# A change to a kernel

A Trainium2 kernel in Tile for eight cores. Each change is traced through the code before it is run; then its result is given, and at the end why.

## The inputs

From the reference program:

~~~python
kernel_name = 'mk_adaln_ffn_d1_seqx_r4_3d3f42'
~~~

The reference program's inputs, by name, type and shape, before any split over the cores:

~~~text
x: bfloat16 [64, 64, 256]
cond_256: bfloat16 [64, 64]
L0_cond_rms_w: bfloat16 [256]
L0_cond_wg_W: bfloat16 [256, 8]
L0_cond_wg_b: bfloat16 [8]
L0_cond_gg_W: bfloat16 [64, 8]
L0_cond_gg_b: bfloat16 [8]
L0_cond_W1: bfloat16 [8, 256, 512]
L0_cond_b1: bfloat16 [8, 512]
L0_cond_W2: bfloat16 [8, 512, 512]
L0_cond_b2: bfloat16 [8, 512]
L0_cond_W3: bfloat16 [8, 512, 256]
L0_cond_b3: bfloat16 [8, 256]
L0_ffn_weight: bfloat16 [256, 256]
L0_ffn_bias: bfloat16 [256]
~~~

## The kernel

This version passes the check below.

~~~python
from concourse import bass, mybir
from concourse.libnrt import PhysicalAddress, get_dma_mask_from_physical, logical_to_physical_core_id
F32 = mybir.dt.float32
BF16 = mybir.dt.bfloat16
FP16 = mybir.dt.float16
U32 = mybir.dt.uint32
I32 = mybir.dt.int32
ACT = mybir.ActivationFunctionType
OP = mybir.AluOpType
AX = mybir.AxisListType
ENG = mybir.EngineType
GROUPS = [list(range(8))]
MAGIC = 1536.0
CAP = 256
CHUNK = 128
def input_shard_spec():
    ax = ("core_a", "core_b", "hbm")
    return {"x": (ax, None, None), "cond_256": (ax, None)}
def kernel(tc, ins, outs):
    nc = tc.nc
    out = outs[0]
    x, cond = ins["x"], ins["cond_256"]
    E = 8
    V, S, T, G, D = nc.vector, nc.scalar, nc.tensor, nc.gpsimd, nc.sync
    with (
        tc.sbuf_pool(name="const", bufs=1) as const,
        tc.sbuf_pool(name="act", bufs=2) as actp,
        tc.psum_pool(name="pacc", bufs=1) as pacc,
        tc.psum_pool(name="ps", bufs=6) as ps,
    ):
        def ptile(shape, dt, name):
            return ps.tile(shape, dt, name=name, tag="ps")
        xk = const.tile([128, 4, 256], BF16, name="xk")
        wg = const.tile([128, 2, 8], BF16, name="wg")
        rw = const.tile([128, 2], BF16, name="rw")
        condb = const.tile([8, 64], BF16, name="condb")
        gg = const.tile([66, 8], BF16, name="gg")
        b12 = const.tile([16, 512], BF16, name="b12")
        b3b = const.tile([8, 256], BF16, name="b3b")
        fw = const.tile([128, 2, 256], BF16, name="fw")
        fb = const.tile([128, 256], BF16, name="fb")
        W1a = const.tile([128, E, 2, 512], BF16, name="W1a")
        W2a = const.tile([128, E, 4, 512], BF16, name="W2a")
        W3a = const.tile([128, E, 4, 256], BF16, name="W3a")
        W1s, W2s, W3s = ([w[:, e] for e in range(E)] for w in (W1a, W2a, W3a))
        def load_expert(e):
            D.dma_start(out=W1s[e], in_=ins["L0_cond_W1"][e].rearrange("(p c) m -> p c m", c=2))
            D.dma_start(out=W2s[e], in_=ins["L0_cond_W2"][e].rearrange("(p c) m -> p c m", c=4))
            D.dma_start(out=W3s[e], in_=ins["L0_cond_W3"][e].rearrange("(p c) m -> p c m", c=4))
        with tc.manual_schedule(engines={ENG.SP}):
            D.dma_start(out=xk[:], in_=x[:, :, :].rearrange("b s h -> (b s) h").rearrange("(p t) h -> p t h", t=4))
            D.dma_start(out=wg[:], in_=ins["L0_cond_wg_W"][:, :].rearrange("(p c) e -> p c e", c=2))
            D.dma_start(out=rw[:], in_=ins["L0_cond_rms_w"][:].rearrange("(p c) -> p c", c=2))
            D.dma_start(out=condb[:], in_=cond[:, :])
            D.dma_start(out=gg[0:64, :], in_=ins["L0_cond_gg_W"][:, :])
            D.dma_start(out=b12[0:8, :], in_=ins["L0_cond_b1"][:, :])
            D.dma_start(out=b12[8:16, :], in_=ins["L0_cond_b2"][:, :])
            load_expert(0)
            D.dma_start(out=b3b[:], in_=ins["L0_cond_b3"][:, :])
            for e in range(1, E):
                load_expert(e)
                if e == 2:
                    D.dma_start(out=fw[:], in_=ins["L0_ffn_weight"][:, :].rearrange("(c p) k -> p c k", p=128))
                    D.dma_start(out=fb[:], in_=ins["L0_ffn_bias"][:].unsqueeze(0).broadcast_to([128, 256]))
        ident = const.tile([128, 128], BF16, name="ident")
        tri = const.tile([128, 128], BF16, name="tri")
        onesb = const.tile([128, 128], BF16, name="onesb")
        ones128 = const.tile([128, 128], F32, name="ones128")
        iot8 = const.tile([128, 4, 8], F32, name="iot8")
        iota512 = const.tile([128, 512], FP16, name="iota512")
        R = const.tile([128, 4, 8, 2], FP16, name="R")
        h2s = [const.tile([128, 4, CAP], BF16, name=f"h2_{i}") for i in range(2)]
        ys = [const.tile([128, 2, 256], BF16, name=f"y_{i}") for i in range(2)]
        eps = const.tile([128, 1], F32, name="eps")
        condT = const.tile([66, 8, 16], BF16, name="condT")
        identf = const.tile([128, 128], F32, name="identf")
        xb = const.tile([128, 4, 256], F32, name="xb")
        one1 = const.tile([1, 1], I32, name="one1")
        magic = const.tile([128, 1], F32, name="magic")
        negm = const.tile([1, 128], FP16, name="negm")
        pwarm = ptile([128, 128], F32, "pwarm")
        def warm(n):
            for _ in range(n):
                T.matmul(pwarm[:], lhsT=onesb[:], rhs=onesb[:], start=True, stop=True, skip_group_check=True)
        with tc.manual_schedule(engines={ENG.Pool, ENG.DVE, ENG.Activation, ENG.PE}):
            S.preload_act_table_set("natural_log_exp_and_others")
            G.memset(ident[:], 0.0)
            G.affine_select(out=ident[:], in_=ident[:], compare_op=OP.not_equal, fill=1.0, base=0,
                            pattern=[[-1, 128]], channel_multiplier=1)
            G.dma_start(out=gg[64:65, :], in_=ins["L0_cond_gg_b"][:].unsqueeze(0))
            G.dma_start(out=gg[65:66, :], in_=ins["L0_cond_wg_b"][:].unsqueeze(0))
            wgf = const.tile([128, 2, 8], F32, name="wgf")
            wghl = const.tile([128, 2, 16], BF16, name="wghl")
            G.tensor_tensor(wgf[:], wg[:], rw[:].unsqueeze(2).broadcast_to([128, 2, 8]), op=OP.mult)
            G.tensor_copy(wghl[:, :, 0:8], wgf[:])
            G.tensor_tensor(wghl[:, :, 8:16], wgf[:], wghl[:, :, 0:8], op=OP.subtract)
            G.memset(tri[:], 0.0)
            G.affine_select(out=tri[:], in_=tri[:], compare_op=OP.is_ge, fill=1.0, base=0,
                            pattern=[[-1, 128]], channel_multiplier=1)
            G.iota(iot8[:], pattern=[[0, 4], [1, 8]], base=0, channel_multiplier=0, allow_small_or_imprecise_dtypes=True)
            G.iota(iota512[:], pattern=[[1, 512]], base=1, channel_multiplier=0, allow_small_or_imprecise_dtypes=True)
            G.iota(R[:, :, :, 0], pattern=[[128, 4], [0, 8]], base=1, channel_multiplier=1, allow_small_or_imprecise_dtypes=True)
            V.memset(onesb[:], 1.0)
            V.memset(one1[:], 1)
            V.memset(eps[:], 1e-6)
            V.memset(magic[:], MAGIC)
            V.memset(negm[:], -MAGIC)
            V.memset(condT[64:66, :, :], 1.0)
            warm(22)
            for t_ in h2s + ys:
                V.memset(t_[:], 0.0)
            V.memset(ones128[:], 1.0)
            V.tensor_scalar(identf[:], ident[:], 1.0 / 127.0, None, op0=OP.mult)
            ssq = const.tile([128, 4], F32, name="ssq")
            junk = const.tile([128, 256], F32, name="junk")
            junk2 = const.tile([128, 256], F32, name="junk2")
            for t in range(2):
                S.activation(junk[:], xk[:, t, :], ACT.Square, accum_out=ssq[:, t:t + 1])
            for t in range(2, 4):
                V.scalar_tensor_tensor(junk2[:], xk[:, t, :], 1.0, xk[:, t, :], op0=OP.mult, op1=OP.mult, accum_out=ssq[:, t:t + 1])
            pts = [ptile([128, 512], BF16, "pst") for _ in range(2)]
            for c in range(2):
                for t in range(4):
                    T.transpose(pts[c][:, t * 128:(t + 1) * 128], xk[:, t, c::2], ident[:])
            pc = ptile([64, 8], BF16, "pc")
            warm(2)
            xT = const.tile([128, 2, 512], BF16, name="xT")
            for c in range(2):
                V.tensor_copy(xT[:, c, :], pts[c][:])
            rstd = const.tile([128, 4], F32, name="rstd")
            S.activation(rstd[:], ssq[:], ACT.Ln, bias=eps[:], scale=1.0 / 256.0)
            S.activation(rstd[:], rstd[:], ACT.Exp, scale=-0.5)
            pl = ptile([128, 4, 8], F32, "pl")
            for c in range(2):
                for t in range(4):
                    for h in range(2):
                        T.matmul(pl[:, t, :], lhsT=xT[:, c, t * 128:(t + 1) * 128], rhs=wghl[:, c, h * 8:h * 8 + 8],
                                 start=(t == 0 and c == 0 and h == 0), stop=(c == 1 and h == 1), skip_group_check=True)
                if c == 0:
                    warm(1)
                    T.transpose(pc[:], condb[:], ident[0:8, 0:8])
                    V.tensor_copy(condT[0:64, :, :], pc[:].unsqueeze(2).broadcast_to([64, 8, 16]))
            warm(2)
            pg = ptile([128, 8], F32, "pg")
            T.matmul(pg[:], lhsT=condT[:].rearrange("p a b -> p (a b)"), rhs=gg[:], start=True, stop=True)
            gen = const.tile([128, 8], F32, name="gen")
            S.copy(gen[:], pg[:])
            warm(2)
            pbb = ptile([128, 4, 16], BF16, "pbb")
            for c in range(4):
                T.transpose(pbb[:, c, :], b12[:, c::4], ident[0:16, 0:16])
            bb = const.tile([128, 4, 16], F32, name="bb")
            S.copy(bb[:], pbb[:])
            warm(21)
            lg = const.tile([128, 4, 8], F32, name="lg")
            for t in range(4):
                V.scalar_tensor_tensor(lg[:, t, :], pl[:, t, :], rstd[:, t:t + 1], gen[:], op0=OP.mult, op1=OP.add)
            top = const.tile([128, 4, 8], F32, name="top")
            topi = const.tile([128, 4, 8], U32, name="topi")
            for t in range(4):
                V.max(top[:, t, :], lg[:, t, :])
            for t in range(4):
                V.max_index(topi[:, t, :], top[:, t, :], lg[:, t, :])
            m0 = const.tile([128, 4, 8], F32, name="m0")
            m1 = const.tile([128, 4, 8], F32, name="m1")
            V.tensor_tensor(m0[:], iot8[:], topi[:, :, 0:1].broadcast_to([128, 4, 8]), op=OP.is_equal)
            V.tensor_tensor(m1[:], iot8[:], topi[:, :, 1:2].broadcast_to([128, 4, 8]), op=OP.is_equal)
            M = const.tile([128, 4, 8], BF16, name="M")
            V.tensor_tensor(M[:], m0[:], m1[:], op=OP.add)
            pp = ptile([128, 5, 8], F32, "pp")
            T.matmul(pp[:, 0:4, :], lhsT=tri[:], rhs=M[:], start=True, stop=False, skip_group_check=True)
            for k in range(4):
                nb = 4 - k
                T.matmul(pp[:, k + 1:5, :], lhsT=onesb[:], rhs=M[:, k:k + 1, :].broadcast_to([128, nb, 8]),
                         start=False, stop=(k == 3), skip_group_check=True)
            ex = const.tile([128, 4, 8], F32, name="ex")
            V.tensor_tensor(ex[:], top[:], top[:, :, 0:1].broadcast_to([128, 4, 8]), op=OP.subtract)
            S.activation(ex[:], ex[:], ACT.Exp)
            cnt = const.tile([1, 33], I32, name="cnt")
            late = const.tile([128, 4, 8], BF16, name="late")
            gt = const.tile([1, 8], F32, name="gt")
            nall = const.tile([1, 8], F32, name="nall")
            V.tensor_scalar(cnt[:, 0:8], pp[0:1, 4, :], 1.0, float(CAP), op0=OP.max, op1=OP.min)
            posm = const.tile([128, 4, 8], F32, name="posm")
            V.scalar_tensor_tensor(posm[:], pp[:, 0:4, :], 1.0, M[:], op0=OP.add, op1=OP.mult)
            V.tensor_scalar(late[:], pp[:, 0:4, :], 128.0, None, op0=OP.is_ge)
            warm(8)
            pn = ptile([1, 8], F32, "pn")
            V.tensor_copy(nall[:], pp[0:1, 4, :])
            G.tensor_scalar(gt[:], nall[:], 128.0, None, op0=OP.is_gt)
            G.tensor_scalar(cnt[:, 9:17], gt[:], 255.0, 1.0, op0=OP.mult, op1=OP.add)
        why = "counts of a 0/1 mask over 512 tokens, clamped above"
        _, (one_v,) = nc.values_load_multi_w_load_instructions(
            one1[0:1, 0:1], engines=[ENG.PE, ENG.Activation, ENG.DVE], min_val=1, max_val=1,
            skip_runtime_bounds_check_because="a constant")
        def shapes(eng, vals, base, mk):
            regs = [eng.shape_register(base + e) for e in range(E)]
            for h in range(2):
                eng.move_shape(regs[4 * h:4 * h + 4], [mk(v) for v in vals[4 * h:4 * h + 4]])
            return regs
        one = lambda v: [(1, v), (1, one_v), (1, one_v), (1, one_v)]
        back = lambda v: [(-1, v), (1, one_v), (1, one_v), (1, one_v)]
        two = lambda v: [(1, v), (CAP, 2), (1, one_v), (1, one_v)]
        pct = ptile([8, 512], BF16, "pct")
        cwT = const.tile([8, 512], BF16, name="cwT")
        cT = [pacc.tile([128, 512], F32, name=f"cT{hc}") for hc in range(2)]
        P = [None] * E
        xg = [None] * E
        gs = [None] * E
        pt_ = [None] * E
        tws = [None] * E
        def gen_P(e, *tts):
            if not tts or tts[0] == 0:
                P[e] = actp.tile([128, 4, CAP], BF16, name="P", bufs=3)
            for tt in tts or range(4):
                V.tensor_scalar(P[e][:, tt, :], iota512[:, 0:CAP], posm[:, tt, e:e + 1], None, op0=OP.is_equal)
        def gather(e):
            g = gs[e] = ptile([128, 2, CAP], F32, "g")
            for hc in range(2):
                for tt in range(4):
                    T.matmul(g[:, hc, :].shape_from_register(peA[e]), lhsT=xk[:, tt, hc::2],
                             rhs=P[e][:, tt, :].shape_from_register(peA[e]), start=(tt == 0), stop=(tt == 3))
        def gather_evac(e):
            g = gs[e]
            xg[e] = actp.tile([128, 2, CAP], BF16, name="xg")
            if e == 0:
                S.activation(xg[e][:, 0, :].shape_from_register(acA[e]), g[:, 0, :].shape_from_register(acA[e]), ACT.Copy)
                V.tensor_copy(xg[e][:, 1, :].shape_from_register(dvA[e]), g[:, 1, :].shape_from_register(dvA[e]))
            else:
                S.activation(xg[e][:].shape_from_register(acG[e]), g[:].shape_from_register(acG[e]), ACT.Copy)
        def tokw(e):
            tw = ptile([128, 2, 2], F32, "tw")
            for j in range(2):
                for tt in range(4):
                    T.matmul(tw[:, j, :], lhsT=P[e][:, tt, j * 128:(j + 1) * 128], rhs=R[:, tt, e, :],
                             start=(tt == 0), stop=(tt == 3))
            tws[e] = actp.tile([128, 2, 2], F32, name="tws")
            V.tensor_copy(tws[e][:], tw[:])
        def gen_PT(e):
            pt_[e] = actp.tile([128, 2, 512], BF16, name="ptw", bufs=3)
            V.tensor_scalar(pt_[e][:, 0, :], iota512[:], tws[e][:, 0, 0:1], tws[e][:, 0, 1:2], op0=OP.is_equal, op1=OP.mult)
            V.tensor_scalar(pt_[e][:, 1, ::-1].shape_from_register(dvC[e]), iota512[:, ::-1].shape_from_register(dvC[e]),
                            tws[e][:, 1, 0:1], tws[e][:, 1, 1:2], op0=OP.is_equal, op1=OP.mult)
        def evac_relu(e, dst, src, bias, m):
            if m % 2 == 0:
                S.activation(dst.shape_from_register(acA[e]), src.shape_from_register(acA[e]), ACT.Relu, bias=bias)
            else:
                V.tensor_scalar(dst.shape_from_register(dvA[e]), src.shape_from_register(dvA[e]), bias, 0.0, op0=OP.add, op1=OP.max)
        def l1(e, mid=None):
            h1 = actp.tile([128, 4, CAP], BF16, name="h1")
            for m in range(4):
                p1 = ptile([128, CAP], F32, "p1")
                for c in range(2):
                    T.matmul(p1[:].shape_from_register(peA[e]), lhsT=W1s[e][:, c, m::4],
                             rhs=xg[e][:, c, :].shape_from_register(peA[e]), start=(c == 0), stop=(c == 1))
                evac_relu(e, h1[:, m, :], p1[:], bb[:, m, e:e + 1], m)
                if mid and m == 1:
                    mid()
            return h1
        def l2(e, h1):
            h2 = h2s[e % 2]
            for m in range(4):
                p2 = ptile([128, CAP], F32, "p2")
                for c in range(4):
                    T.matmul(p2[:].shape_from_register(peA[e]), lhsT=W2s[e][:, c, m::4],
                             rhs=h1[:, c, :].shape_from_register(peA[e]), start=(c == 0), stop=(c == 3))
                evac_relu(e, h2[:, m, :], p2[:], bb[:, m, 8 + e:9 + e], m)
            return h2
        def l3(e, h2):
            y = ys[e % 2]
            for j in range(2):
                py = ptile([128, 256], F32, "py")
                for c in range(4):
                    o_, r_ = py[:], W3s[e][:, c, :]
                    if j:
                        o_, r_ = o_.shape_from_register(peL[e]), r_.shape_from_register(peL[e])
                    T.matmul(o_, lhsT=h2[:, c, j * 128:(j + 1) * 128], rhs=r_, start=(c == 0), stop=(c == 3))
                if j:
                    V.tensor_copy(y[:, j, :].shape_from_register(dvL[e]), py[:].shape_from_register(dvL[e]))
                else:
                    S.copy(y[:, j, :], py[:])
        def l3_last(e, h2):
            y = ys[e % 2]
            for hc in range(2):
                cs = slice(hc * 128, hc * 128 + 128)
                for j in range(2):
                    py = ptile([128, 128], F32, "py")
                    for c in range(4):
                        T.matmul(py[:], lhsT=h2[:, c, j * 128:(j + 1) * 128], rhs=W3s[e][:, c, cs], start=(c == 0), stop=(c == 3))
                    (V.tensor_copy if j else S.copy)(y[:, j, cs], py[:])
        def combine_half(e, hc):
            y = ys[e % 2]
            for j in range(2):
                o_ = cT[hc][:, ::-1] if j else cT[hc][:]
                reg = (peC1 if j else peC0)[e]
                T.matmul(o_.shape_from_register(reg), lhsT=y[:, j, hc * 128:(hc + 1) * 128],
                         rhs=(pt_[e][:, j, ::-1] if j else pt_[e][:, j, :]).shape_from_register(reg), start=False,
                         stop=(e == E - 1 and j == 1), skip_group_check=True)
        def combine(e):
            for hc in range(2):
                combine_half(e, hc)
        fabs = const.tile([128, 2], F32, name="fabs")
        wsc = const.tile([128, 1], F32, name="wsc")
        thr = const.tile([128, 2], F32, name="thr")
        qpos = const.tile([128, 2, 256], BF16, name="qpos")
        qw = const.tile([128, 2, 256], BF16, name="qw")
        qwT = const.tile([128, 2, 256], FP16, name="qwT")
        csum = const.tile([1, 256], FP16, name="csum")
        ones16 = const.tile([128, 1], FP16, name="ones16")
        def ffn_w(e):
            if e == 1:
                V.memset(ones16[:], 1.0)
            if e in (1, 2):
                V.tensor_reduce(fabs[:, e - 1:e], fw[:, e - 1, :], AX.X, OP.add, apply_absolute_value=True)
            if e == 3:
                pw = ptile([128, 2], F32, "pw")
                T.matmul(pw[:], lhsT=ones128[:], rhs=fabs[:], start=True, stop=True)
                V.tensor_reduce(wsc[:], pw[:], AX.X, OP.add)
                V.tensor_scalar(wsc[:], wsc[:], 1.0 / 65536.0, None, op0=OP.mult)
                V.tensor_scalar(thr[:, 0:1], wsc[:], 0.5, None, op0=OP.mult)
                V.tensor_scalar(thr[:, 1:2], wsc[:], -0.5, None, op0=OP.mult)
                V.tensor_scalar(qpos[:], fw[:], thr[:, 1:2], None, op0=OP.is_lt)
            if e in (4, 5):
                V.scalar_tensor_tensor(qw[:, e - 4, :], fw[:, e - 4, :], thr[:, 0:1], qpos[:, e - 4, :], op0=OP.is_gt, op1=OP.subtract)
            if e == 6:
                for c in range(2):
                    pq = ptile([128, 256], BF16, "pq")
                    for oc in range(2):
                        T.transpose(pq[:, oc * 128:(oc + 1) * 128], qw[:, oc, c * 128:(c + 1) * 128], ident[:])
                    S.copy(qwT[:, c, :], pq[:])
            if e == 7:
                pcs = ptile([1, 256], F32, "pcs")
                for c in range(2):
                    T.matmul(pcs[:], lhsT=ones16[:], rhs=qwT[:, c, :], start=(c == 0), stop=(c == 1))
                S.copy(csum[:], pcs[:])
        am = const.tile([128, 2], F32, name="am")
        Po = const.tile([128, 4, CHUNK], BF16, name="Po")
        xo = const.tile([128, 2, CHUNK], BF16, name="xo")
        two_ = const.tile([128, 2], F32, name="two_")
        pto = const.tile([128, 512], BF16, name="pto")
        ho = [const.tile([128, 4, CHUNK], BF16, name=f"ho{i}") for i in range(2)]
        yo = const.tile([128, 256], BF16, name="yo")
        W1o = const.tile([128, 2, 512], BF16, name="W1o")
        W2o = const.tile([128, 4, 512], BF16, name="W2o")
        W3o = const.tile([128, 4, 256], BF16, name="W3o")
        pose = const.tile([128, 4], F32, name="pose")
        Re = const.tile([128, 4, 2], FP16, name="Re")
        be = const.tile([128, 4, 2], F32, name="be")
        order = const.tile([1, 8], F32, name="order")
        todo = const.tile([1, 16], I32, name="todo")
        many = const.tile([1, 1], I32, name="many")
        pos2 = const.tile([128, 4, 16], F32, name="pos2")
        def overflow_chunk(k):
            _, (ek,) = nc.values_load_multi_w_load_instructions(
                todo[0:1, bass.ds(k + 8, 1)], engines=[ENG.DVE], min_val=0, max_val=7, skip_runtime_bounds_check_because="three bits")
            _, (rk,) = nc.values_load_multi_w_load_instructions(
                todo[0:1, bass.ds(k, 1)], engines=[ENG.DVE], min_val=0, max_val=15, skip_runtime_bounds_check_because="four bits")
            es = bass.ds(ek, 1)
            V.tensor_copy(pose[:], pos2[:, :, bass.ds(rk, 1)].rearrange("p t a -> p (t a)"))
            for tt in range(4):
                V.tensor_scalar(Po[:, tt, :], iota512[:, 256:256 + CHUNK], pose[:, tt:tt + 1], None, op0=OP.is_equal)
            V.tensor_copy(W1o[:], W1a[:, es].rearrange("p a c m -> p (a c) m"))
            V.tensor_copy(Re[:], R[:, :, es, :].rearrange("p t a k -> p t (a k)"))
            V.tensor_copy(be[:, :, 0:1], bb[:, :, es])
            V.tensor_copy(be[:, :, 1:2], bb[:, :, bass.ds(ek + 8, 1)])
            po_ = ptile([128, 2, CHUNK], F32, "po_")
            for hc in range(2):
                for tt in range(4):
                    T.matmul(po_[:, hc, :], lhsT=xk[:, tt, hc::2], rhs=Po[:, tt, :], start=(tt == 0), stop=(tt == 3), skip_group_check=True)
            S.copy(xo[:], po_[:])
            V.tensor_copy(W2o[:], W2a[:, es].rearrange("p a c m -> p (a c) m"))
            pt2 = ptile([128, 2], F32, "pt2")
            for tt in range(4):
                T.matmul(pt2[:], lhsT=Po[:, tt, :], rhs=Re[:, tt, :], start=(tt == 0), stop=(tt == 3))
            V.tensor_copy(two_[:], pt2[:])
            V.tensor_scalar(pto[:], iota512[:], two_[:, 0:1], two_[:, 1:2], op0=OP.is_equal, op1=OP.mult)
            V.tensor_copy(W3o[:], W3a[:, es].rearrange("p a c m -> p (a c) m"))
            for i, (src, dst, nk, W) in enumerate(((xo, ho[0], 2, W1o), (ho[0], ho[1], 4, W2o))):
                for m in range(4):
                    pm = ptile([128, CHUNK], F32, "pm")
                    for c in range(nk):
                        T.matmul(pm[:], lhsT=W[:, c, m::4], rhs=src[:, c, :], start=(c == 0), stop=(c == nk - 1))
                    S.activation(dst[:, m, :], pm[:], ACT.Relu, bias=be[:, m, i:i + 1])
            py = ptile([128, 256], F32, "pyo")
            for c in range(4):
                T.matmul(py[:], lhsT=ho[1][:, c, :], rhs=W3o[:, c, :], start=(c == 0), stop=(c == 3))
            S.copy(yo[:], py[:])
            for hc in range(2):
                T.matmul(cT[hc][:], lhsT=yo[:, hc * 128:(hc + 1) * 128], rhs=pto[:], start=False, stop=True, skip_group_check=True)
        def overflow():
            ranked = const.tile([1, 16], F32, name="ranked")
            over = const.tile([1, 16], F32, name="over")
            with tc.If(most > CAP):
                V.scalar_tensor_tensor(ranked[:, 0:8], nall[:], 16.0, iot8[0:1, 0, :], op0=OP.mult, op1=OP.add)
                V.tensor_scalar(ranked[:, 8:16], ranked[:, 0:8], 8.0 - 16.0 * CHUNK, None, op0=OP.add)
                V.tensor_scalar(over[:], ranked[:], 16.0 * CAP + 15.5, None, op0=OP.is_gt)
                with nc.allow_low_precision(reason="a count up to 16"):
                    V.tensor_reduce(many[:], over[:], AX.X, OP.add)
                V.max(order[:], ranked[:])
                V.tensor_copy(todo[:, 8:16], order[:])
                V.tensor_scalar(todo[:, 0:8], todo[:, 8:16], 15, None, op0=OP.bitwise_and)
                V.tensor_scalar(todo[:, 8:16], todo[:, 8:16], 7, None, op0=OP.bitwise_and)
                V.tensor_copy(pos2[:, :, 0:8], posm[:])
                V.tensor_scalar(pos2[:, :, 8:16], posm[:], -float(CHUNK), None, op0=OP.add)
                n_over = nc.values_load(many[0:1, 0:1], engines=[ENG.PE, ENG.Activation, ENG.DVE, ENG.Pool, ENG.SP],
                                        min_val=0, max_val=8, skip_runtime_bounds_check_because="512 tokens have 1024 places")
                with tc.For_i(0, n_over, 1, hint_engines=()) as k:
                    overflow_chunk(k)
        den = const.tile([128, 4], F32, name="den")
        pw2 = const.tile([128, 4, 2], F32, name="pw2")
        cwbf = const.tile([128, 4, 8], BF16, name="cwbf")
        sums = const.tile([128, 4, 4], F32, name="sums")
        with tc.manual_schedule(engines={ENG.DVE, ENG.Activation, ENG.PE, ENG.Pool}):
            _, n_e = nc.values_load_multi_w_load_instructions(
                cnt[0:1, 0:8], engines=[ENG.PE, ENG.Activation], min_val=1, max_val=CAP, skip_runtime_bounds_check_because=why)
            peA = shapes(T, n_e, 0, one)
            acA = shapes(S, n_e, 0, one)
            for tt in range(4):
                T.matmul(pn[:], lhsT=onesb[:, 0:1], rhs=late[:, tt, :], start=(tt == 0), stop=(tt == 3))
            gen_P(0)
            V.tensor_scalar(cnt[:, 17:25], pn[:], 1.0, None, op0=OP.max)
            V.tensor_scalar(cnt[:, 25:33], pn[:], -1.0, 512.0, op0=OP.mult, op1=OP.add)
            G.tensor_tensor(sums[:, :, 0:4], ex[:, :, 0:4], ex[:, :, 4:8], op=OP.add)
            G.tensor_tensor(sums[:, :, 0:2], sums[:, :, 0:2], sums[:, :, 2:4], op=OP.add)
            G.tensor_tensor(den[:].unsqueeze(2), sums[:, :, 0:1], sums[:, :, 1:2], op=OP.add)
            V.reciprocal(den[:], den[:])
            G.tensor_tensor(pw2[:], ex[:, :, 0:2], den[:].unsqueeze(2).broadcast_to([128, 4, 2]), op=OP.mult)
            G.tensor_tensor(m0[:], m0[:], pw2[:, :, 0:1].broadcast_to([128, 4, 8]), op=OP.mult)
            G.tensor_tensor(m1[:], m1[:], pw2[:, :, 1:2].broadcast_to([128, 4, 8]), op=OP.mult)
            G.tensor_tensor(R[:, :, :, 1], m0[:], m1[:], op=OP.add)
            G.tensor_tensor(cwbf[:], m0[:], m1[:], op=OP.add)
            V.tensor_reduce(cnt[:, 8:9], nall[:], AX.X, OP.max)
            gather(0)
            gen_P(1, 0)
            _, n_d = nc.values_load_multi_w_load_instructions(
                cnt[0:1, 0:8], engines=[ENG.DVE], min_val=1, max_val=CAP, skip_runtime_bounds_check_because=why)
            dvA = shapes(V, n_d, 0, one)
            gather_evac(0)
            _, vals = nc.values_load_multi_w_load_instructions(
                cnt[0:1, 8:33], engines=[ENG.PE, ENG.Activation, ENG.DVE, ENG.Pool, ENG.SP], min_val=1, max_val=512,
                skip_runtime_bounds_check_because=why)
            most = vals[0]
            warm(6)
            gen_P(1, 1, 2)
            h1 = l1(0, mid=lambda: gen_P(1, 3))
            peL = shapes(T, vals[1:9], 8, one)
            acG = shapes(S, n_e, 8, two)
            dvL = shapes(V, vals[1:9], 8, one)
            gather(1)
            gather_evac(1)
            peC1 = shapes(T, vals[9:17], 24, back)
            dvC = shapes(V, vals[9:17], 16, back)
            tokw(0)
            tokw(1)
            h2 = l2(0, h1)
            gen_P(2)
            peC0 = shapes(T, vals[17:25], 16, one)
            l3(0, h2)
            for e in range(1, E - 1):
                h1 = l1(e)
                if e == 1:
                    gen_PT(0)
                    for t in range(4):
                        T.transpose(pct[:, t * 128:(t + 1) * 128], cwbf[:, t, :], ident[:])
                    S.copy(cwT[:], pct[:])
                gather(e + 1)
                gather_evac(e + 1)
                h2 = l2(e, h1)
                if e == 1:
                    gen_PT(1)
                tokw(e + 1)
                if e + 2 < E:
                    gen_P(e + 2)
                if e == 1:
                    for hc in range(2):
                        T.matmul(cT[hc][:], lhsT=b3b[:, hc * 128:(hc + 1) * 128], rhs=cwT[:], start=True, stop=False, skip_group_check=True)
                ffn_w(e)
                combine(e - 1)
                gen_PT(e + 1)
                l3(e, h2)
            h1 = l1(E - 1)
        overflow()
        with tc.manual_schedule(engines={ENG.DVE, ENG.Activation, ENG.PE}):
            h2 = l2(E - 1, h1)
            ffn_w(E - 1)
            combine(E - 2)
            l3_last(E - 1, h2)
            for hc in range(2):
                combine_half(E - 1, hc)
                V.tensor_reduce(am[:, hc:hc + 1], cT[hc][:], AX.X, OP.max, apply_absolute_value=True)
            pwarm2 = ptile([128, 128], F32, "pwarm2")
            def warm2(n):
                for _ in range(n):
                    T.matmul(pwarm2[:], lhsT=onesb[:], rhs=onesb[:], start=True, stop=True, skip_group_check=True)
            warm2(9)
        G.tensor_tensor(xb[:], xk[:], fb[:].unsqueeze(1).broadcast_to([128, 4, 256]), op=OP.add)
        amx = const.tile([128, 1], F32, name="amx")
        ga = const.tile([128, 8], F32, name="ga")
        isc = const.tile([128, 1], F32, name="isc")
        inv = const.tile([128, 1], F32, name="inv")
        sc = const.tile([128, 1], F32, name="sc")
        spans = (slice(0, 128), slice(128, 256), slice(256, 512))
        q1 = [[const.tile([128, 256], FP16, name=f"q1_{c}{h}") for h in range(3)] for c in range(2)]
        q1c = [[const.tile([128, 256], FP16, name=f"q1c_{c}{h}") for h in range(3)] for c in range(2)]
        o = [const.tile([128, 256], BF16, name=f"o{t}") for t in range(4)]
        every = const.tile([128, 4, 8, 256], BF16, name="every")
        with tc.manual_schedule(engines={ENG.PE, ENG.DVE, ENG.Activation}):
            pmx = ptile([128, 2, 128], F32, "pmx")
            for hc in range(2):
                T.matmul(pmx[:, hc, :], lhsT=am[:, hc:hc + 1].broadcast_to([128, 128]), rhs=identf[:], start=True, stop=True)
                if hc == 0:
                    warm2(4)
            V.tensor_reduce(amx[:], pmx[:], AX.XY, OP.max)
            po = [ptile([128, 256], F32, "po") for _ in range(4)]
            for t in range(4):
                T.matmul(po[t][:], lhsT=negm[:], rhs=csum[:], start=True, stop=False)
            warm2(18)
        with tc.collective(replica_groups=GROUPS, shared_outs=[ga[:]], sems=1) as cc:
            (recv,) = cc.sems
            inc = cc.remote_dma_broadcast_einops(ga[:], amx[:], remote_sem=recv, repeat="R p f -> S p (R f)")
            cc.wait_inc(recv, inc, acquire=[ga[:]])
        with tc.manual_schedule(engines={ENG.PE, ENG.DVE, ENG.Activation, ENG.Pool}):
            V.tensor_reduce(isc[:], ga[:], AX.X, OP.max)
            V.reciprocal(inv[:], isc[:])
            def quant(c, h):
                w = spans[h].stop - spans[h].start
                if c == 0 and h < 2:
                    V.tensor_scalar(q1[c][h][:, 0:w], cT[c][:, spans[h]], inv[:], MAGIC, op0=OP.mult, op1=OP.add)
                else:
                    S.activation(q1[c][h][:, 0:w], cT[c][:, spans[h]], ACT.Identity, bias=magic[:], scale=inv[:])
            def clamp(c, h):
                w = spans[h].stop - spans[h].start
                V.tensor_scalar(q1c[c][h][:, 0:w], q1[c][h][:, 0:w], MAGIC - 128.0, MAGIC + 127.0, op0=OP.max, op1=OP.min)
            def ffn(t):
                h, off = (t, 0) if t < 2 else (2, (t - 2) * 128)
                for c in range(2):
                    T.matmul(po[t][:], lhsT=q1c[c][h][:, off:off + 128], rhs=qwT[:, c, :], start=False, stop=(c == 1))
            def store(t):
                V.scalar_tensor_tensor(o[t][:], po[t][:], sc[:], xb[:, t, :], op0=OP.mult, op1=OP.add)
            for c, h in ((0, 0), (1, 0), (0, 1), (1, 1), (1, 2), (0, 2)):
                quant(c, h)
                if (c, h) == (0, 1):
                    V.tensor_tensor(sc[:], isc[:], wsc[:], op=OP.mult)
                if h < 2:
                    clamp(c, h)
                if c == 1 and h < 2:
                    ffn(h)
            store(0)
            clamp(1, 2)
            clamp(0, 2)
            for t in (2, 3):
                ffn(t)
            for t in (1, 2, 3):
                store(t)
        rows = out[:, :, :].rearrange("b s h -> (b s h)").rearrange("(r p t f) -> t p r f", r=8, p=128, t=4)
        with tc.collective(replica_groups=GROUPS, shared_outs=[every[:]], sems=8) as cc:
            for arm in tc.SwitchCoreId([ENG.Pool, ENG.SP, ENG.Activation], n=256):
                rank = arm.logical % 8
                phys = [logical_to_physical_core_id(arm.logical % 128 - rank + r, arm.node_id_4, trn_type="TRN2") for r in range(8)]
                masks = [get_dma_mask_from_physical(p, phys[0]) for p in phys]
                count = [bin(m).count("1") for m in masks]
                if rank:
                    to = PhysicalAddress.from_phys(phys[0])
                    for t in range(4):
                        cc.remote_dma(every[:, t, rank, :], o[t][:], remote_sem=cc.sems[t if rank >= 4 else 4 + t],
                                      pid=to.pnc, routing_id=to.rid, dma_engine_mask=masks[rank])
                else:
                    cc.wait_entry_barrier(synchronizes=[every[:]])
                    for t in range(4):
                        cc.wait_inc(cc.sems[t], sum(count[4:]), acquire=[every[:, t, 4:8, :]])
                    for t in range(4):
                        cc.wait_inc(cc.sems[4 + t], sum(count[1:4]), acquire=[every[:, t, 1:4, :]])
                    def own(t):
                        S.dma_start(out=rows[t][:, 0, :], in_=o[t][:])
                    def put(t, lo, hi):
                        D.dma_start(out=rows[t][:, lo:hi, :], in_=every[:, t, lo:hi, :])
                    for t in range(4):
                        own(t)
                    put(0, 1, 4)
                    put(1, 1, 4)
                    put(0, 4, 8)
                    put(2, 1, 4)
                    put(1, 4, 8)
                    put(3, 1, 4)
                    for t in range(2, 4):
                        put(t, 4, 8)
~~~

## The check

Each version is built for the chip and then run in the instruction-level simulator with its race detector on. The run must end, and the outputs must be finite and agree with the reference within bounds. A version can fail by a data race, a semaphore race, a deadlock, NaN or inf, wrong values, a read of memory that it has not written, or a refusal by the build. The simulator fills memory that was never written with NaN and refuses most reads of bytes that still belong to an earlier tile. Tile gives a tile its slot at its first write; tiles of one tag take their slots in the order in which the code first writes them, while other ready work may be reordered; a deadlock over slots is found when the kernel is built.

## Change 1, to the kernel above

~~~diff
--- before.py
+++ after.py
@@ -106,7 +106,7 @@
             V.memset(magic[:], MAGIC)
             V.memset(negm[:], -MAGIC)
             V.memset(condT[64:66, :, :], 1.0)
-            warm(22)
+            warm(13)
             for t_ in h2s + ys:
                 V.memset(t_[:], 0.0)
             V.memset(ones128[:], 1.0)
@@ -122,14 +122,18 @@
             for c in range(2):
                 for t in range(4):
                     T.transpose(pts[c][:, t * 128:(t + 1) * 128], xk[:, t, c::2], ident[:])
+            warm(2)
             pc = ptile([64, 8], BF16, "pc")
-            warm(2)
+            T.transpose(pc[:], condb[:], ident[0:8, 0:8])
+            S.copy(condT[0:64, :, :], pc[:].unsqueeze(2).broadcast_to([64, 8, 16]))
             xT = const.tile([128, 2, 512], BF16, name="xT")
             for c in range(2):
                 V.tensor_copy(xT[:, c, :], pts[c][:])
             rstd = const.tile([128, 4], F32, name="rstd")
             S.activation(rstd[:], ssq[:], ACT.Ln, bias=eps[:], scale=1.0 / 256.0)
             S.activation(rstd[:], rstd[:], ACT.Exp, scale=-0.5)
+            warm(5)
+            pg = ptile([128, 8], F32, "pg")
             pl = ptile([128, 4, 8], F32, "pl")
             for c in range(2):
                 for t in range(4):
@@ -137,12 +141,7 @@
                         T.matmul(pl[:, t, :], lhsT=xT[:, c, t * 128:(t + 1) * 128], rhs=wghl[:, c, h * 8:h * 8 + 8],
                                  start=(t == 0 and c == 0 and h == 0), stop=(c == 1 and h == 1), skip_group_check=True)
                 if c == 0:
-                    warm(1)
-                    T.transpose(pc[:], condb[:], ident[0:8, 0:8])
-                    V.tensor_copy(condT[0:64, :, :], pc[:].unsqueeze(2).broadcast_to([64, 8, 16]))
-            warm(2)
-            pg = ptile([128, 8], F32, "pg")
-            T.matmul(pg[:], lhsT=condT[:].rearrange("p a b -> p (a b)"), rhs=gg[:], start=True, stop=True)
+                    T.matmul(pg[:], lhsT=condT[:].rearrange("p a b -> p (a b)"), rhs=gg[:], start=True, stop=True)
             gen = const.tile([128, 8], F32, name="gen")
             S.copy(gen[:], pg[:])
             warm(2)
@@ -183,8 +182,6 @@
             V.tensor_scalar(cnt[:, 0:8], pp[0:1, 4, :], 1.0, float(CAP), op0=OP.max, op1=OP.min)
             posm = const.tile([128, 4, 8], F32, name="posm")
             V.scalar_tensor_tensor(posm[:], pp[:, 0:4, :], 1.0, M[:], op0=OP.add, op1=OP.mult)
-            V.tensor_scalar(late[:], pp[:, 0:4, :], 128.0, None, op0=OP.is_ge)
-            warm(8)
             pn = ptile([1, 8], F32, "pn")
             V.tensor_copy(nall[:], pp[0:1, 4, :])
             G.tensor_scalar(gt[:], nall[:], 128.0, None, op0=OP.is_gt)
@@ -224,8 +221,8 @@
             g = gs[e]
             xg[e] = actp.tile([128, 2, CAP], BF16, name="xg")
             if e == 0:
-                S.activation(xg[e][:, 0, :].shape_from_register(acA[e]), g[:, 0, :].shape_from_register(acA[e]), ACT.Copy)
-                V.tensor_copy(xg[e][:, 1, :].shape_from_register(dvA[e]), g[:, 1, :].shape_from_register(dvA[e]))
+                for hc in range(2):
+                    S.activation(xg[e][:, hc, :].shape_from_register(acA[e]), g[:, hc, :].shape_from_register(acA[e]), ACT.Copy)
             else:
                 S.activation(xg[e][:].shape_from_register(acG[e]), g[:].shape_from_register(acG[e]), ACT.Copy)
         def tokw(e):
@@ -292,7 +289,7 @@
             y = ys[e % 2]
             for j in range(2):
                 o_ = cT[hc][:, ::-1] if j else cT[hc][:]
-                reg = (peC1 if j else peC0)[e]
+                reg = T.shape_register((24 if j else 16) + e)
                 T.matmul(o_.shape_from_register(reg), lhsT=y[:, j, hc * 128:(hc + 1) * 128],
                          rhs=(pt_[e][:, j, ::-1] if j else pt_[e][:, j, :]).shape_from_register(reg), start=False,
                          stop=(e == E - 1 and j == 1), skip_group_check=True)
@@ -415,9 +412,12 @@
                 cnt[0:1, 0:8], engines=[ENG.PE, ENG.Activation], min_val=1, max_val=CAP, skip_runtime_bounds_check_because=why)
             peA = shapes(T, n_e, 0, one)
             acA = shapes(S, n_e, 0, one)
+            warm(8)
             for tt in range(4):
                 T.matmul(pn[:], lhsT=onesb[:, 0:1], rhs=late[:, tt, :], start=(tt == 0), stop=(tt == 3))
-            gen_P(0)
+            gen_P(0, 0, 1)
+            V.tensor_scalar(late[:], pp[:, 0:4, :], 128.0, None, op0=OP.is_ge)
+            gen_P(0, 2, 3)
             V.tensor_scalar(cnt[:, 17:25], pn[:], 1.0, None, op0=OP.max)
             V.tensor_scalar(cnt[:, 25:33], pn[:], -1.0, 512.0, op0=OP.mult, op1=OP.add)
             G.tensor_tensor(sums[:, :, 0:4], ex[:, :, 0:4], ex[:, :, 4:8], op=OP.add)
@@ -448,13 +448,11 @@
             dvL = shapes(V, vals[1:9], 8, one)
             gather(1)
             gather_evac(1)
-            peC1 = shapes(T, vals[9:17], 24, back)
             dvC = shapes(V, vals[9:17], 16, back)
             tokw(0)
             tokw(1)
             h2 = l2(0, h1)
             gen_P(2)
-            peC0 = shapes(T, vals[17:25], 16, one)
             l3(0, h2)
             for e in range(1, E - 1):
                 h1 = l1(e)
@@ -465,7 +463,11 @@
                     S.copy(cwT[:], pct[:])
                 gather(e + 1)
                 gather_evac(e + 1)
+                if e == 1:
+                    peC1 = shapes(T, vals[9:17], 24, back)
                 h2 = l2(e, h1)
+                if e == 1:
+                    peC0 = shapes(T, vals[17:25], 16, one)
                 if e == 1:
                     gen_PT(1)
                 tokw(e + 1)
~~~

### Trace

1. The hunks in order.
   - Hunk 1: `warm(22)` becomes `warm(13)`, which touches only `pwarm` and `onesb`.
   - Hunk 2: `warm(2)` moves in front of `pc`. The transpose into `pc` and the copy into `condT[0:64]` move up, and the copy changes from V to S. `warm(5)` is added, and the `pg` tile call goes ahead of `pl`.
   - Hunk 3: the `pg` matmul moves between the c=0 and c=1 halves of the `pl` matmuls.
   - Hunk 4: the write of `late` and `warm(8)` leave the routing block.
   - Hunk 5: expert 0's second gather half is evacuated by S with `acA[0]`, instead of V with `dvA[0]`.
   - Hunk 6: `combine_half` takes its register by number, 24+e or 16+e.
   - Hunk 7: `warm(8)` now precedes the `pn` matmuls. `gen_P(0)` is split, and the `late` write sits between its halves.
   - Hunks 8 and 9: `peC1` and `peC0` are loaded in the loop at e == 1, around `l2`.

2. Hunk 1. Could `warm(13)` read anything unwritten? `V.memset(onesb[:], 1.0)` still precedes it in the code. Each of these matmuls is a complete group with `start=True`. Nothing reads `pwarm`, so the number of repeats carries no value.

3. Hunk 2, operands. `T.transpose(pc[:], condb[:], ident[0:8, 0:8])` reads `condb` [8,64], written by an SP DMA, and `ident`, written by G before it. The output `pc` is [64,8] BF16 in PSUM, as before. `S.copy(condT[0:64, :, :], pc[:]...broadcast_to([64, 8, 16]))` has ScalarE reading PSUM. The Trainium skill's PSUM page allows ScalarE to read any dtype there at element alignment, and the output is SBUF. Rows 64:66 come from `V.memset(condT[64:66, :, :], 1.0)`. Together they fill all 66 rows that the `pg` matmul reads, and `gg` rows 0:64, 64 and 65 each have a DMA. These operands are complete.

4. Hunks 2 and 3, slots of tag `ps` (6 slots). First writes in code order are pwarm, pst, pst, pc, pl, pg, pbb. The early `ptile` call for `pg` takes nothing, since the slot comes at its first write, which falls after the c=0 matmuls of `pl`. Even if none were released, the first six, pwarm, pst, pst, pc, pl, pg, take 6 slots. `pbb` is the seventh. It can take `pc`'s slot, because `pc`'s only reader, the S copy, waits for nothing but the transpose and the earlier S work. On S the order is Square, Square, condT copy, Ln, Exp, gen copy. Ln needs `ssq` from S and V, neither of which waits on PE's later work. No ring forms.

5. Does the `pg` matmul with `start=True` disturb the open `pl` group? They are two live tiles, each padded to its own bank. The clear of the written bits covers only the bank of the output, as the Trainium skill's PSUM page says. `pl` itself starts only at t=0, c=0, h=0; its columns for t=1..3 find clear bits and overwrite, and then c=1 adds. The interleaving is harmless.

6. Hunks 4 and 7, question: who writes `late` before the `pn` matmuls read it? The declaration is `late = const.tile([128, 4, 8], BF16, name="late")`, with no memset. Before the change the sole writer, `V.tensor_scalar(late[:], pp[:, 0:4, :], 128.0, ...)`, stood in the routing block. That line is removed. In the second block the order is now:
   - `warm(8)`
   - `for tt in range(4): T.matmul(pn[:], lhsT=onesb[:, 0:1], rhs=late[:, tt, :], ...)`
   - `gen_P(0, 0, 1)`
   - `V.tensor_scalar(late[:], pp[:, 0:4, :], 128.0, None, op0=OP.is_ge)`

   By hand: tt=0 reads `late[:, 0, :]`, 8 bf16 on 128 partitions, and no instruction traced so far has written them. The same holds for tt=1, 2 and 3.

7. Could tracking put V's write first in time? Dependencies follow the traced accesses: the matmul comes first as a reader, so it has no earlier writer to wait for. The later write is a write after a read and must wait for the matmuls. The wait points the wrong way and makes the unwritten read certain rather than occasional. `late` is also a single tile outside any loop, so no former trip filled it. The bytes are never-written SBUF, or bytes with no slot given yet, since a slot comes at the first write.

8. What follows from it? `pn` would sum NaN, and `cnt[:, 17:25]` and `cnt[:, 25:33]` derive from it and become the shapes for `peC1`, `dvC` and `peC0`. All of that comes after the bad read, so the read is met first.

9. Does a deadlock arise around `late`? The V order is gen_P(0,0,1), late, gen_P(0,2,3), cnt. The matmuls into `pn` need only `onesb` and a `ps` slot, and V's `late` needs them finished. `pp` stays live until then, alongside pwarm and pn, which leaves slots for `g`. No cycle is visible.

10. Hunk 5. For hc 0 and 1, S copies `g[:, hc, :]` under `acA[0]`, of size n_e[0]. PE wrote the same n columns under `peA[0]`, and `acA` is loaded before this. `dvA` is still loaded on V for `evac_relu`. The shapes agree.

11. Hunks 6, 8 and 9. The base of `peC1` is 24 and of `peC0` is 16, matching `(24 if j else 16) + e`. `peL` uses 8..15 and `peA` 0..7, so there is no overlap. The first combine is `combine(0)` at e == 1, after `ffn_w(1)`. On PE both loads come earlier in the same trip, and for e = 2..6 and the tail (combine(6), combine_half(7)) they stay loaded. `vals[9:17]` and `vals[17:25]` are loaded earlier for PE. Whether a repeated `T.shape_register` call returns the same register is not shown in the printed lines; it would matter only later.

12. Weighing: the remaining edits close on their own lines, but the `pn` matmuls read `late` ahead of its only write on every schedule. A builder refusal of a tile read before its first write is a smaller possibility, and NaN in `pn` is only the consequence. The forecast is a failure by a read of memory never written, at `rhs=late[:, tt, :]` with tt=0.

Verdict before the run: it reads memory that it has not written, or goes out of bounds (chance of passing: 2 in 100).

### Result

The version read memory that it had not written, or went out of bounds.

~~~text
concourse.bass_interp.WorkerFailure: Worker process crashed during simulation: 1 (exit code 1), 2 (exit code 1), 3 (exit code 1), 4 (exit code 1), 5 (exit code 1), 6 (exit code 1), 7 (exit code 1), 8 (exit code 1)
Worker 1 raised RuntimeError: Attempt to read data for sbuf tensor late_335 (id: 53) accessed memory that's uninitialized
(The other workers' errors are in this exception's `raised`, and on stderr.)
~~~

## Trying a fix

Step 6 found this fault: `late_335` (id 53), which worker 1 reports as uninitialized, is the tile `late` read by the `pn` matmuls. The repair must place its write before those matmuls; moving only the loop keeps the write between the halves of `gen_P(0)`.

~~~diff
--- before.py
+++ after.py
@@ -414,8 +414,8 @@
             acA = shapes(S, n_e, 0, one)
             warm(8)
+            gen_P(0, 0, 1)
+            V.tensor_scalar(late[:], pp[:, 0:4, :], 128.0, None, op0=OP.is_ge)
             for tt in range(4):
                 T.matmul(pn[:], lhsT=onesb[:, 0:1], rhs=late[:, tt, :], start=(tt == 0), stop=(tt == 3))
-            gen_P(0, 0, 1)
-            V.tensor_scalar(late[:], pp[:, 0:4, :], 128.0, None, op0=OP.is_ge)
             gen_P(0, 2, 3)
             V.tensor_scalar(cnt[:, 17:25], pn[:], 1.0, None, op0=OP.max)
~~~

The write covers all 4 by 8 columns of `late` on 128 partitions before the four matmuls read them, and Tile orders that pair. `pn` still precedes both `cnt` operations and `gather(0)`. Only `pwarm`, `pp` and `pn` need PSUM slots there, so six suffice. The remaining risk is a fault hidden so far, chiefly the repeated `T.shape_register` calls or the later loads of `peC1` and `peC0`; it looks small. Chance of passing: 90 in 100.

The patched version passed the check.

The pass confirms that the version with `late` written before the four `pn` matmuls satisfies the check; the patched version was not run on a chip. It cures the fault and gives up no part of the change: the halves of `gen_P(0)` still enclose the write. The loop could also stand after `gen_P(0, 2, 3)`, ahead of the `cnt[:, 17:25]` write. No run tested the other hunks alone.

## Why change 1 failed

Tile orders accesses as the code traces them: a read waits for writes traced before it, not for those traced after it, and a write traced later waits for the read. This rests on Tile's dependency tracking and the order of the lines. In the starting kernel the `late` write stood in the earlier block, ahead of the matmuls.

On a chip (not run) PE would sum whatever bytes lay there into `pn`. That feeds `cnt[:, 17:25]` and `cnt[:, 25:33]`, from which the combine shapes are loaded, so counts would be wrong: real harm, by the code.

The trace in hindsight. The forecast was right, and by the true cause. Steps 6 and 7 decided it, and both hold. The failing run leaves the register doubt of step 11 unsettled, but the patched version keeps `T.shape_register((24 if j else 16) + e)` and passed, so the simulator accepts it there. The same pass agrees with the slot order of step 4, the interleaved `pl` and `pg` groups of step 5 and the evacuation by S alone of step 10, though it tested none of them alone.

To carry over. When a change moves a tile's only write between blocks, find the first read of that tile in code order and check that the write still precedes it; Tile makes a later write wait for the read, not the reverse.
